# A change to a kernel

A Trainium2 kernel in Tile for eight cores. Each change is traced through the code before it is run; then its result is given, and at the end why.

## The inputs

From the reference program:

~~~python
kernel_name = 'mk_macaron_d1_jaxref_r8_b7d470'
_drawn_inputs = setup_float32
def setup_float32(seed: int=0):
    np.random.seed(seed)
    _w = jnp.asarray
    def _L0_attn_setup():
        import jax, jax.numpy as jnp
        import numpy as np
        B, T, C = (4, 512, 128)
        H = 16
        D = C // H
        W_SCALE = 0.02
        key = jax.random.key(0)
        ks = jax.random.split(key, 9)
        inp = {'x': jax.random.normal(ks[0], (B, T, C), dtype=jnp.float32)}
        for i, nm in enumerate(['q', 'k', 'v', 'o']):
            inp[f'W{nm}'] = jax.random.normal(ks[1 + i], (C, C), dtype=jnp.float32) * W_SCALE
            inp[f'b{nm}'] = jnp.zeros((C,), dtype=jnp.float32)
        return inp
    _L0_attn_in = _L0_attn_setup()
    def _L0_ffn_setup():
        import jax, jax.numpy as jnp
        import numpy as np
        E = 8
        K = 2
        CAP_FACTOR = 1.0
        key = jax.random.key(0)
        k0, k1, k2, k3 = jax.random.split(key, 4)
        B, S, M, H = (4, 256, 128, 512)
        x = jax.random.normal(k0, (B, S, M), jnp.float32)
        wg = jax.random.normal(k1, (M, E), jnp.float32) * 0.02
        w1 = jax.random.normal(k2, (E, M, H), jnp.float32) * 0.02
        b1 = jnp.zeros((E, H), jnp.float32)
        w2 = jax.random.normal(k3, (E, H, M), jnp.float32) * 0.02
        b2 = jnp.zeros((E, M), jnp.float32)
        return {'x': x, 'wg': wg, 'w1': w1, 'b1': b1, 'w2': w2, 'b2': b2}
    _L0_ffn_in = _L0_ffn_setup()
    _d = {'L0_attn_x': _L0_attn_in['x'], 'L0_attn_Wq': _L0_attn_in['Wq'], 'L0_attn_bq': _L0_attn_in['bq'], 'L0_attn_Wk': _L0_attn_in['Wk'], 'L0_attn_bk': _L0_attn_in['bk'], 'L0_attn_Wv': _L0_attn_in['Wv'], 'L0_attn_bv': _L0_attn_in['bv'], 'L0_attn_Wo': _L0_attn_in['Wo'], 'L0_attn_bo': _L0_attn_in['bo'], 'L0_ffn_wg': _L0_ffn_in['wg'], 'L0_ffn_w1': _L0_ffn_in['w1'], 'L0_ffn_b1': _L0_ffn_in['b1'], 'L0_ffn_w2': _L0_ffn_in['w2'], 'L0_ffn_b2': _L0_ffn_in['b2']}
    _x0 = _d['L0_attn_x']
    _d['L0_attn_x'] = jax.random.normal(jax.random.fold_in(jax.random.key(0), 1), (8, 512, 128), dtype=_x0.dtype)
    del _x0
    return _d
def setup_float32(seed=0):
    import zlib
    import numpy as np
    out = dict(_drawn_inputs(seed))
    spreads = {'L0_attn_bq': (0.0, 2.0),
     'L0_attn_bk': (0.0, 2.0),
     'L0_attn_bv': (0.0, 0.369),
     'L0_attn_bo': (0.0, 0.1),
     'L0_ffn_b1': (0.0, 0.381),
     'L0_ffn_b2': (0.0, 0.1)}
    factors = {'L0_attn_Wq': 37.826, 'L0_attn_Wk': 23.844, 'L0_attn_Wv': 8.0}
    for name, (base, spread) in spreads.items():
        noise = np.random.default_rng([zlib.crc32(name.encode()), seed]).standard_normal(out[name].shape)
        drawn = base * np.exp(spread * noise) if base else spread * noise
        out[name] = jnp.asarray(drawn.astype(out[name].dtype))
    for name, factor in factors.items():
        out[name] = (out[name] * factor).astype(out[name].dtype)
    return out
def setup_inputs():
    return {k: jnp.asarray(v).astype(jnp.bfloat16) for k, v in setup_float32(0).items()}
~~~

## The kernel

This version passes the check below.

~~~python
import ml_dtypes
import numpy as np
import concourse.bass as bass
from concourse import mybir
from concourse.kernels.custom_comms.mesh import tile_mesh_allgather_device
BF = mybir.dt.bfloat16
F32 = mybir.dt.float32
ALU = mybir.AluOpType
ACTF = mybir.ActivationFunctionType
AX = mybir.AxisListType
GROUPS = [list(range(8))]
CAP = 1024.0
def input_shard_spec():
    return {"L0_attn_x": (("core_a", "core_b", "hbm"), None, None)}
def bc(ap, axis, n):
    a = ap.unsqueeze(axis)
    shape = list(a.shape)
    shape[axis] = n
    return a.to_broadcast(shape)
def kernel(tc, ins, outs):
    nc = tc.nc
    x, out = ins["L0_attn_x"], outs[0]
    p = np.arange(128)
    ident = np.eye(128)
    lstr = (p[:, None] < p[None, :]).astype(np.float64)
    blk16 = ((p[:, None] // 8) == np.arange(16)[None, :]).astype(np.float64)
    bmask = ((p[:, None] // 8) == (p[None, :] // 8)).astype(np.float64)
    fold = np.eye(128)
    fold[127, :] = -1.0
    fold[:, 127] = 0.0
    ctab = nc.inline_tensor(
        np.concatenate([ident, fold, lstr, bmask, blk16], 1).astype(ml_dtypes.bfloat16), name="ctab"
    )
    lt = np.zeros((8, 8, 128), np.float32)
    for me in range(8):
        lt[me, :me, :] = 1.0
    ltab = nc.inline_tensor(lt.astype(ml_dtypes.bfloat16), name="ltab")
    with (
        tc.sbuf_pool(name="const", bufs=1) as cp,
        tc.sbuf_pool(name="work", bufs=1) as wp,
        tc.sbuf_pool(name="hp", bufs=8) as hp,
        tc.sbuf_pool(name="xgp", bufs=3) as xgp,
        tc.psum_pool(name="pu", bufs=2) as pu,
        tc.psum_pool(name="py", bufs=1) as py,
        tc.psum_pool(name="pm", bufs=3) as pm,
    ):
        x_bf = cp.tile([128, 4, 128], BF, name="x_bf")
        xr = x[:, :, :].rearrange("b (p j) c -> p (b j) c", p=128)
        ct = cp.tile([128, 528], BF, name="ct")
        wg = cp.tile([128, 8], BF, name="wg")
        w1r = cp.tile([128, 8, 512], BF, name="w1r")
        w1 = cp.tile([128, 8, 512], BF, name="w1")
        w2 = cp.tile([128, 8, 4, 128], BF, name="w2")
        wraw = cp.tile([128, 4, 128], BF, name="wraw")
        w1v = ins["L0_ffn_w1"][:, :, :].rearrange("e c h -> c e h")
        w2v = ins["L0_ffn_w2"][:, :, :].rearrange("e (p k) c -> p e k c", k=4)
        nc.sync.dma_start(out=x_bf[:, 0:2, :], in_=xr[:, 0:2, :])
        nc.scalar.dma_start(out=x_bf[:, 2:4, :], in_=xr[:, 2:4, :])
        nc.sync.dma_start(out=ct[:], in_=ctab[:, :])
        nc.scalar.dma_start(out=wg[:], in_=ins["L0_ffn_wg"][:, :])
        nc.scalar.preload_act_table_set("natural_log_exp_and_others")
        for i in range(4):
            e = slice(2 * i, 2 * i + 2)
            nc.sync.dma_start(out=w1r[:, e, :], in_=w1v[:, e, :])
        idn, fld, lst, bm, b16 = ct[:, 0:128], ct[:, 128:256], ct[:, 256:384], ct[:, 384:512], ct[:, 512:528]
        pid = nc.gpsimd.partition_id()
        lme = cp.tile([8, 128], BF, name="lme")
        nc.gpsimd.dma_start(out=lme[:], in_=ltab[bass.ds(pid, 1), :, :].rearrange("o r p -> (o r) p"))
        b2s = cp.tile([8, 128], BF, name="b2s")
        nc.sync.dma_start(out=w1[127:128, :, :], in_=ins["L0_ffn_b1"][:, :].unsqueeze(0))
        nc.sync.dma_start(out=b2s[:], in_=ins["L0_ffn_b2"][:, :])
        nc.sync.dma_start(out=w2[:, 0:2, :, :], in_=w2v[:, 0:2, :, :])
        bkv = cp.tile([2, 256], BF, name="bkv")
        nc.gpsimd.memset(bkv[:, 0:128], 1.0)
        nc.gpsimd.memset(bkv[:, 128:256], 0.0)
        bq2 = cp.tile([2, 128], BF, name="bq2")
        nc.gpsimd.memset(bq2[:], 1.0)
        bo = cp.tile([1, 128], BF, name="bo")
        hold = cp.tile([1, 32], BF, name="hold")
        def late_loads(cnt):
            nc.sync.dma_start(out=hold[:], in_=cnt)
            nc.sync.dma_start(out=w2[:, 2:4, :, :], in_=w2v[:, 2:4, :, :])
            nc.sync.dma_start(out=w2[:, 4:8, :, :], in_=w2v[:, 4:8, :, :])
            for i, n in enumerate("qkvo"):
                nc.sync.dma_start(out=wraw[:, i, :], in_=ins["L0_attn_W" + n][:, :])
            nc.sync.dma_start(out=bkv[0:1, 0:128], in_=ins["L0_attn_bk"][:].unsqueeze(0))
            nc.sync.dma_start(out=bkv[0:1, 128:256], in_=ins["L0_attn_bv"][:].unsqueeze(0))
            nc.sync.dma_start(out=bq2[0:1, :], in_=ins["L0_attn_bq"][:].unsqueeze(0))
            nc.sync.dma_start(out=bo[:], in_=ins["L0_attn_bo"][:].unsqueeze(0))
        junk = cp.tile([128, 512], BF, name="junk")
        nc.vector.memset(junk[:], 1.0)
        one2 = cp.tile([2, 512], BF, name="one2")
        nc.vector.memset(one2[:], 1.0)
        onec = cp.tile([128, 1], BF, name="onec")
        nc.vector.memset(onec[:], 1.0)
        one8 = cp.tile([8, 128], BF, name="one8")
        nc.vector.memset(one8[:], 1.0)
        epsr = cp.tile([1, 8], BF, name="epsr")
        for e in range(8):
            nc.vector.memset(epsr[:, e : e + 1], -1e-7 * e)
        e127 = cp.tile([1, 128], BF, name="e127")
        nc.vector.memset(e127[:], 0.0)
        nc.vector.memset(e127[:, 127:128], 1.0)
        epst = cp.tile([128, 1], F32, name="epst")
        nc.vector.memset(epst[:], 1e-5)
        neg1 = cp.tile([128, 1], F32, name="neg1")
        nc.vector.memset(neg1[:], -1.0)
        H0, H1 = slice(0, 2), slice(2, 4)
        xnf = []
        for i in range(2):
            t = wp.tile([128, 4, 128], BF, name="xnf%d" % i)
            nc.gpsimd.memset(t[:, :, 127:128], 1.0)
            xnf.append(t)
        class Norm:
            def __init__(self, xin, xn, tg, ncol):
                self.xin, self.xn, self.tg, self.ncol = xin, xn, tg, ncol
                self.st = wp.tile([128, 4, 6], F32, name="st" + tg)
                self.mv = wp.tile([128, 4, 2], F32, name="mv" + tg)
                self.lg = wp.tile([128, 4], F32, name="lg" + tg)
                self.rs = wp.tile([128, 4], F32, name="rs" + tg)
                self.xt = wp.tile([128, 4, 128], BF, name="xt" + tg)
            def stats(self, js):
                for j in range(js.start, js.stop):
                    nc.vector.bn_stats(self.st[:, j, :], self.xin[:, j, :])
                for j in range(js.start, js.stop):
                    nc.vector.bn_aggr(self.mv[:, j, :], self.st[:, j, :])
                nc.scalar.activation(self.lg[:, js], self.mv[:, js, 1], ACTF.Ln, bias=epst[:])
                nc.scalar.activation(self.rs[:, js], self.lg[:, js], ACTF.Exp, scale=-0.5)
            def apply(self, js, copy=None):
                n = js.stop - js.start
                tp = pm.tile([128, n, 128], BF, name="tp", tag="m")
                for j in range(js.start, js.stop):
                    nc.vector.tensor_scalar(
                        self.xn[:, j, 0 : self.ncol], self.xin[:, j, 0 : self.ncol],
                        self.mv[:, j, 0:1], self.rs[:, j : j + 1], ALU.subtract, ALU.mult,
                    )
                    nc.tensor.transpose(tp[:, j - js.start, :], self.xn[:, j, :], idn)
                nc.vector.tensor_copy(self.xt[:, js, :], tp[:])
        NE = 3
        DVE_RELU = {(4, 1), (5, 1), (6, 1), (7, 1)}
        class Ffn:
            def __init__(self, xin, nrm, tg, res):
                self.xin, self.xt, self.tg, self.res = xin, nrm.xt, tg, res
                self.w1k = w1[:].rearrange("c e (p k) -> c e k p", k=4)
                self.hs = [None] * 8
                self.xg = {}
                self.mx = wp.tile([128, 4, 8], F32, name="mx" + tg)
                self.acc = wp.tile([128, 4, 128], F32, name="acc" + tg)
                self.lps = None
                self.xflat = self.xt[:].rearrange("c j t -> c (j t)")
            def logits(self, js):
                if self.lps is None:
                    self.lps = pm.tile([128, 4, 8], F32, name="lps" + self.tg, tag="m")
                for j in range(js.start, js.stop):
                    nc.tensor.matmul(self.lps[:, j, :], lhsT=self.xt[:, j, :], rhs=wgf[:, 0:8], start=True, stop=False)
                    nc.tensor.matmul(self.lps[:, j, :], lhsT=self.xt[:, j, :], rhs=wgf[:, 8:16], start=False, stop=True)
                for j in range(js.start, js.stop):
                    nc.vector.max(self.mx[:, j, :], self.lps[:, j, :])
            def counts(self):
                tg, mx = self.tg, self.mx
                M = wp.tile([128, 4, 2, 8], BF, name="M" + tg)
                self.M = M
                nc.vector.tensor_tensor(M[:], bc(self.lps[:], 2, 2), bc(mx[:, :, 0:2], 3, 8), ALU.is_equal)
                Mf = M[:].rearrange("p j k e -> p j (k e)")
                self.Mf = Mf
                cps = pm.tile([1, 2, 16], F32, name="cps", tag="m")
                for i in range(2):
                    nc.tensor.matmul(cps[:], lhsT=onec[:], rhs=Mf[:, 2 * i : 2 * i + 2, :], start=(i == 0), stop=(i == 1))
                cnt = wp.tile([1, 32], BF, name="cnt" + tg)
                nc.vector.tensor_copy(cnt[:], cps[:].rearrange("p i f -> p (i f)"))
                every = wp.tile([8, 32], BF, name="every" + tg)
                self.every, self.cnt = every, cnt
                with tc.collective(replica_groups=GROUPS, shared_outs=[every[:]], sems=1) as cc:
                    (recv,) = cc.sems
                    inc = cc.remote_dma_broadcast_einops(
                        every[:], cnt[:], remote_sem=recv, repeat="R p f -> S (R p) f"
                    )
                    cc.wait_inc(recv, inc, acquire=[every[:]])
            def weights(self):
                tg, mx = self.tg, self.mx
                g = wp.tile([128, 4, 2], F32, name="g" + tg)
                d = wp.tile([128, 4], F32, name="d" + tg)
                ex = wp.tile([128, 4], F32, name="ex" + tg)
                nc.vector.tensor_tensor(d[:], mx[:, :, 1], mx[:, :, 0], ALU.subtract)
                nc.scalar.activation(ex[:], d[:], ACTF.Exp)
                nc.vector.tensor_scalar(d[:], ex[:], 1.0, 2.0, ALU.add, ALU.mult)
                nc.vector.reciprocal(g[:, :, 0], d[:])
                nc.vector.tensor_tensor(g[:, :, 1], g[:, :, 0], ex[:], ALU.mult)
                self.MG = wp.tile([128, 4, 2, 8], F32, name="MG" + tg)
                nc.vector.tensor_tensor(self.MG[:], self.M[:], bc(g[:], 3, 8), ALU.mult)
            def positions(self):
                Mf = self.Mf
                self.pos = pm.tile([128, 4, 16], F32, name="pos", tag="m")
                for j in range(4):
                    nc.tensor.matmul(self.pos[:], lhsT=lst, rhs=bc(Mf[:, j, :], 1, 4), start=(j == 0), stop=False)
                for j in range(3):
                    nc.tensor.matmul(self.pos[:, j + 1 : 4, :], lhsT=idn, rhs=bc(Mf[:, j, :], 1, 3 - j), start=False, stop=False)
            def gates(self):
                tg, every, pos = self.tg, self.every, self.pos
                for i in range(2):
                    nc.tensor.matmul(pos[:], lhsT=lme[:], rhs=bc(every[:, 16 * i : 16 * i + 16], 1, 4), start=False, stop=False)
                    nc.tensor.matmul(
                        pos[:, :, 8:16], lhsT=one8[:], rhs=bc(every[:, 16 * i : 16 * i + 8], 1, 4), start=False, stop=(i == 1)
                    )
                V = wp.tile([128, 4, 16], F32, name="V" + tg)
                nc.vector.scalar_tensor_tensor(
                    V[:], pos[:], CAP, self.MG[:].rearrange("p j k e -> p j (k e)"), ALU.is_lt, ALU.mult
                )
                self.Gb = wp.tile([128, 4, 8], BF, name="Gb" + tg)
                nc.vector.tensor_tensor(self.Gb[:], V[:, :, 0:8], V[:, :, 8:16], ALU.add)
                self.G = wp.tile([128, 4, 8], F32, name="G" + tg)
                nc.vector.tensor_tensor(self.G[:], V[:, :, 0:8], V[:, :, 8:16], ALU.add)
            def gate_rows(self):
                gtp = pm.tile([8, 4, 128], F32, name="gtp", tag="m")
                for j in range(4):
                    nc.tensor.matmul(gtp[:, j, :], lhsT=self.Gb[:, j, :], rhs=idn, start=True, stop=True)
                self.gt = wp.tile([8, 4, 128], BF, name="gt" + self.tg)
                nc.vector.tensor_copy(self.gt[:], gtp[:])
            def gated(self, e):
                gb = pm.tile([128, 4, 128], F32, name="gb", tag="m")
                for j in range(4):
                    nc.tensor.matmul(
                        gb[:, j, :], lhsT=self.Gb[:, j, e : e + 1].to_broadcast([128, 128]), rhs=idn, start=True, stop=True
                    )
                xg = xgp.tile([128, 4, 128], BF, name="xg", tag="xg")
                nc.vector.tensor_tensor(xg[:], gb[:], self.xt[:], ALU.mult)
                self.xg[e] = xg[:].rearrange("c j t -> c (j t)")
            def up(self, e, a):
                if a == 0:
                    self.hs[e] = hp.tile([128, 4, 512], BF, name="h", tag="h")
                ps = pu.tile([128, 2, 512], F32, name="ups", tag="u")
                for i in range(2):
                    nc.tensor.matmul(
                        ps[:, i, :], lhsT=self.w1k[:, e, 2 * a + i, :], rhs=self.xg.get(e, self.xflat), start=True, stop=True
                    )
                h = self.hs[e][:, 2 * a : 2 * a + 2, :]
                if (e, a) in DVE_RELU:
                    nc.vector.tensor_scalar(h, ps[:], 0.0, None, ALU.max)
                else:
                    nc.scalar.activation(h, ps[:], ACTF.Relu)
            def down(self, o, e, j, start, stop):
                for k in range(4):
                    nc.tensor.matmul(
                        o, lhsT=self.hs[e][:, k, 128 * j : 128 * j + 128], rhs=w2[:, e, k, :],
                        start=start and k == 0, stop=stop and k == 3,
                    )
            def early_down(self, e, j):
                if j == 0:
                    self.yp = pm.tile([128, 4, 128], F32, name="yp", tag="m")
                self.down(self.yp[:, j, :], e, j, True, True)
                if j == 3:
                    for i in range(4):
                        nc.vector.scalar_tensor_tensor(
                            self.acc[:, i, :], self.yp[:, i, :], self.G[:, i, e : e + 1],
                            (self.xin if e == 0 else self.acc)[:, i, :], ALU.mult, ALU.add,
                        )
            def add(self, js, y):
                nc.vector.tensor_tensor(self.res[:, js, :], y, self.acc[:, js, :], ALU.add)
            def run(self, after01, after2, after3, extra=lambda u: None):
                todo = []
                def fill(u, n):
                    while todo and n > 0 and todo[0][0] <= u:
                        _, k, fn = todo.pop(0)
                        fn()
                        n -= k
                yt = {}
                def acc_down(y, e, j, start, stop):
                    def fn():
                        if y not in yt:
                            if y == "A":
                                yt[y] = py.tile([128, 2, 128], F32, name="yA", tag="y")
                            else:
                                yt[y] = pm.tile([128, 1, 128], F32, name="y" + y, tag="m")
                        jj = j if y == "A" else 0
                        if start:
                            nc.tensor.matmul(yt[y][:, jj, :], lhsT=self.gt[:, j, :], rhs=b2s[:], start=(jj == 0), stop=False)
                        self.down(yt[y][:, jj, :], e, j, False, stop)
                    return fn
                for u in range(16):
                    e, a = u // 2, u % 2
                    self.up(e, a)
                    extra(u)
                    if u == 0:
                        self.weights()
                    if u == 1:
                        self.positions()
                    if u == 2:
                        self.gates()
                        self.gated(3)
                    if u >= 5 and a == 0 and e + 2 < 8:
                        self.gated(e + 2)
                    if u == 5:
                        self.gated(4)
                    if u == 8:
                        self.gate_rows()
                    if a == 1:
                        if e < NE:
                            for j in range(4):
                                todo.append((u + 2, 4, (lambda e=e, j=j: self.early_down(e, j))))
                        elif e < 7:
                            for j in range(2):
                                todo.append((u + 2, 4, acc_down("A", e, j, e == NE, False)))
                    if u >= 3:
                        fill(u, 8)
                fill(99, 999)
                for e in range(NE, 7):
                    acc_down("C", e, 2, e == NE, False)()
                for e in range(NE, NE + 2):
                    acc_down("D", e, 3, e == NE, False)()
                for j in range(2):
                    acc_down("A", 7, j, False, j == 1)()
                self.add(H0, yt["A"][:])
                after01()
                acc_down("C", 7, 2, False, True)()
                self.add(slice(2, 3), yt["C"][:])
                for e in range(NE + 2, 8):
                    acc_down("D", e, 3, False, e == 7)()
                after2()
                self.add(slice(3, 4), yt["D"][:])
                after3()
        ENG = {mybir.EngineType.SP, mybir.EngineType.PE, mybir.EngineType.Activation, mybir.EngineType.DVE}
        with tc.manual_schedule(engines=ENG):
            def keep_warm(n):
                warm = py.tile([128, 512], F32, name="warm", tag="y")
                for i in range(n):
                    nc.tensor.matmul(warm[:], lhsT=junk[:, 0:128], rhs=junk[:], start=True, stop=True)
            keep_warm(6)
            n1 = Norm(x_bf, xnf[0], "1", 127)
            n1.stats(H0)
            n1.stats(H1)
            wgp = pm.tile([128, 8], F32, name="wgp", tag="m")
            nc.tensor.matmul(wgp[:], lhsT=e127[:], rhs=epsr[:], start=True, stop=False)
            nc.tensor.matmul(wgp[:], lhsT=fld, rhs=wg[:], start=False, stop=True)
            wgf = cp.tile([128, 16], BF, name="wgf")
            x1 = wp.tile([128, 4, 128], F32, name="x1")
            f1 = Ffn(x_bf, n1, "1", x1)
            def fold_w1(e, on_act):
                wps = pm.tile([128, 512], F32, name="wps", tag="m")
                nc.tensor.matmul(wps[:], lhsT=fld, rhs=w1r[:, e, :], start=True, stop=True)
                if on_act:
                    nc.scalar.activation(w1[0:127, e, :], wps[0:127, :], ACTF.Copy)
                else:
                    nc.vector.tensor_copy(w1[0:127, e, :], wps[0:127, :])
            n1.apply(H0)
            nc.vector.tensor_copy(wgf[:, 0:8], wgp[:])
            nc.vector.tensor_tensor(wgf[:, 8:16], wgp[:], wgf[:, 0:8], ALU.subtract)
            n1.apply(H1)
            fold_w1(0, True)
            fold_w1(1, True)
            f1.logits(H0)
            f1.logits(H1)
            f1.counts()
            late_loads(f1.cnt[:])
            fold_w1(2, True)
            keep_warm(4)
            def fold_rest(u):
                if u == 0:
                    fold_w1(3, False)
                if u == 1:
                    fold_w1(4, False)
                if u in (4, 5, 6):
                    fold_w1(u + 1, True)
            xn2 = wp.tile([128, 4, 128], BF, name="xn2")
            n2 = Norm(x1, xn2, "2", 128)
            xt2 = n2.xt
            fq = wp.tile([128, 512], BF, name="fq")
            eq = wp.tile([128, 512], F32, name="eq")
            rq = wp.tile([128, 512], F32, name="rq")
            fk = wp.tile([128, 4, 128], BF, name="fk")
            ek = wp.tile([128, 4, 128], F32, name="ek")
            rk = wp.tile([128, 4, 128], F32, name="rk")
            vv = wp.tile([128, 4, 144], BF, name="vv")
            nc.gpsimd.memset(vv[:, :, 128:144], 1.0)
            wt = cp.tile([128, 4, 128], BF, name="wt")
            def prep_attn():
                wps = pm.tile([128, 4, 128], BF, name="wtp", tag="m")
                for i in range(4):
                    nc.tensor.transpose(wps[:, i, :], wraw[:, i, :], idn)
                nc.scalar.activation(wt[:], wps[:], ACTF.Copy)
            kq = {}
            def project(js):
                n = js.stop - js.start
                kps = pu.tile([128, n, 256], F32, name="kps", tag="u")
                for i in range(n):
                    j = js.start + i
                    nc.tensor.matmul(kps[:, i, :], lhsT=one2[:, 0:128], rhs=bkv[:], start=True, stop=False)
                    nc.tensor.matmul(kps[:, i, :], lhsT=xt2[:, j, :], rhs=wt[:, 1:3, :].rearrange("c w o -> c (w o)"), start=False, stop=True)
                qps = pm.tile([128, 128 * n], F32, name="qps", tag="m")
                nc.tensor.matmul(qps[:], lhsT=bq2[:], rhs=one2[:, 0 : 128 * n], start=True, stop=False)
                nc.tensor.matmul(qps[:], lhsT=wt[:, 0, :], rhs=xt2[:, js, :].rearrange("c j t -> c (j t)"), start=False, stop=True)
                kq[js.start] = kps, qps
            def phi1(js):
                kps, qps = kq[js.start]
                ts = slice(128 * js.start, 128 * js.stop)
                nc.vector.tensor_scalar(rk[:, js, :], kps[:, :, 0:128], 1.0, None, ALU.min)
                nc.scalar.activation(ek[:, js, :], rk[:, js, :], ACTF.Exp, bias=neg1[:])
            def phi2(js):
                kps, qps = kq[js.start]
                ts = slice(128 * js.start, 128 * js.stop)
                nc.scalar.activation(vv[:, js, 0:128], kps[:, :, 128:256], ACTF.Copy)
                nc.vector.tensor_tensor(fk[:, js, :], ek[:, js, :], kps[:, :, 0:128], ALU.max)
                nc.scalar.activation(rq[:, ts], qps[:], ACTF.Relu, bias=1.0, scale=-1.0)
                nc.scalar.activation(eq[:, ts], rq[:, ts], ACTF.Exp, scale=-1.0)
            def phi3(js):
                kps, qps = kq[js.start]
                ts = slice(128 * js.start, 128 * js.stop)
                nc.vector.tensor_tensor(fq[:, ts], eq[:, ts], qps[:], ALU.max)
            def f1_a01():
                n2.stats(H0)
                prep_attn()
            def f1_a2():
                n2.stats(slice(2, 3))
                n2.apply(H0)
            def f1_a3():
                n2.stats(slice(3, 4))
                project(H0)
                phi1(H0)
                n2.apply(H1)
                phi2(H0)
                keep_warm(4)
                project(H1)
                phi1(H1)
                phi3(H0)
                phi2(H1)
            f1.run(f1_a01, f1_a2, f1_a3, fold_rest)
            kv = pm.tile([128, 144], F32, name="kv", tag="m")
            keep_warm(4)
            for j in range(4):
                nc.tensor.matmul(kv[:], lhsT=fk[:, j, :], rhs=vv[:, j, :], start=(j == 0), stop=(j == 3))
            kvm = wp.tile([128, 144], BF, name="kvm")
            nc.vector.tensor_tensor(kvm[:], kv[:], ct[:, 384:528], ALU.mult)
            phi3(H1)
            keep_warm(2)
            o = wp.tile([128, 4, 128], BF, name="o")
            den = wp.tile([128, 4, 16], F32, name="den")
            rden = wp.tile([128, 4, 16], F32, name="rden")
            ot = wp.tile([128, 4, 128], BF, name="ot")
            x2 = wp.tile([128, 4, 128], F32, name="x2")
            n3 = Norm(x2, xnf[1], "3", 127)
            x3 = wp.tile([128, 4, 128], BF, name="x3")
            f2 = Ffn(x2, n3, "3", x3)
            nps, aps = {}, {}
            for js in (H0, H1):
                nps[js.start] = pu.tile([128, 2, 144], F32, name="nps", tag="u")
                for i in range(2):
                    j = js.start + i
                    nc.tensor.matmul(nps[js.start][:, i, :], lhsT=fq[:, 128 * j : 128 * j + 128], rhs=kvm[:], start=True, stop=True)
            keep_warm(4)
            otps = {}
            for js in (H0, H1):
                np_ = nps[js.start]
                nc.vector.tensor_scalar(den[:, js, :], np_[:, :, 128:144], 1e-6, None, ALU.max)
                nc.vector.reciprocal(rden[:, js, :], den[:, js, :])
                nc.vector.tensor_tensor(
                    o[:, js, :].rearrange("p j (h e) -> p j h e", h=16),
                    np_[:, :, 0:128].rearrange("p j (h e) -> p j h e", h=16),
                    bc(rden[:, js, :], 3, 8),
                    ALU.mult,
                )
                otp = pm.tile([128, 2, 128], BF, name="otp", tag="m")
                for i in range(2):
                    j = js.start + i
                    nc.tensor.transpose(otp[:, i, :], o[:, j, :], idn)
                nc.scalar.activation(ot[:, js, :], otp[:], ACTF.Copy)
                keep_warm(2)
                ap_ = pm.tile([128, 2, 128], F32, name="aps", tag="m")
                aps[js.start] = ap_
                for i in range(2):
                    j = js.start + i
                    nc.tensor.matmul(ap_[:, i, :], lhsT=one2[0:1, 0:128], rhs=bo[:], start=True, stop=False)
                    nc.tensor.matmul(ap_[:, i, :], lhsT=ot[:, j, :], rhs=wt[:, 3, :], start=False, stop=True)
            keep_warm(4)
            for js in (H0, H1):
                nc.vector.tensor_tensor(x2[:, js, :], aps[js.start][:], x1[:, js, :], ALU.add)
                n3.stats(js)
            keep_warm(4)
            n3.apply(H0)
            n3.apply(H1)
            f2.logits(H0)
            keep_warm(2)
            f2.logits(H1)
            f2.counts()
            keep_warm(2)
            f2.run(lambda: None, lambda: None, lambda: None)
        every = cp.tile([128, 8, 512], BF, name="gath")
        tile_mesh_allgather_device(
            tc, every[:], x3[:].rearrange("p j c -> p (j c)"), "R p f -> S p R f", replica_groups=GROUPS
        )
        nc.sync.dma_start(out=out[:, :, :].rearrange("r (p j) c -> p r (j c)", p=128), in_=every[:])
~~~

## The check

Each version is built for the chip and then run in the instruction-level simulator with its race detector on. The run must end, and the outputs must be finite and agree with the reference within bounds. A version can fail by a data race, a semaphore race, a deadlock, NaN or inf, wrong values, a read of memory that it has not written, or a refusal by the build. The simulator fills memory that was never written with NaN and refuses most reads of bytes that still belong to an earlier tile. Tile gives a tile its slot at its first write; tiles of one tag take their slots in the order in which the code first writes them, while other ready work may be reordered; a deadlock over slots is found when the kernel is built.

## Change 1, to the kernel above

~~~diff
--- before.py
+++ after.py
@@ -38,11 +38,11 @@
     with (
         tc.sbuf_pool(name="const", bufs=1) as cp,
         tc.sbuf_pool(name="work", bufs=1) as wp,
-        tc.sbuf_pool(name="hp", bufs=8) as hp,
-        tc.sbuf_pool(name="xgp", bufs=3) as xgp,
+        tc.sbuf_pool(name="hp", bufs=5) as hp,
+        tc.sbuf_pool(name="prp", bufs=4) as prp,
         tc.psum_pool(name="pu", bufs=2) as pu,
-        tc.psum_pool(name="py", bufs=1) as py,
-        tc.psum_pool(name="pm", bufs=3) as pm,
+        tc.psum_pool(name="py", bufs=2) as py,
+        tc.psum_pool(name="pm", bufs=2) as pm,
     ):
         x_bf = cp.tile([128, 4, 128], BF, name="x_bf")
         xr = x[:, :, :].rearrange("b (p j) c -> p (b j) c", p=128)
@@ -126,28 +126,34 @@
                     nc.vector.bn_aggr(self.mv[:, j, :], self.st[:, j, :])
                 nc.scalar.activation(self.lg[:, js], self.mv[:, js, 1], ACTF.Ln, bias=epst[:])
                 nc.scalar.activation(self.rs[:, js], self.lg[:, js], ACTF.Exp, scale=-0.5)
-            def apply(self, js, copy=None):
-                n = js.stop - js.start
-                tp = pm.tile([128, n, 128], BF, name="tp", tag="m")
+            def normalise(self, js):
                 for j in range(js.start, js.stop):
                     nc.vector.tensor_scalar(
                         self.xn[:, j, 0 : self.ncol], self.xin[:, j, 0 : self.ncol],
                         self.mv[:, j, 0:1], self.rs[:, j : j + 1], ALU.subtract, ALU.mult,
                     )
+            def transpose(self, js, on_act=False):
+                n = js.stop - js.start
+                tp = pm.tile([128, n, 128], BF, name="tp", tag="m")
+                for j in range(js.start, js.stop):
                     nc.tensor.transpose(tp[:, j - js.start, :], self.xn[:, j, :], idn)
-                nc.vector.tensor_copy(self.xt[:, js, :], tp[:])
-        NE = 3
-        DVE_RELU = {(4, 1), (5, 1), (6, 1), (7, 1)}
+                if on_act:
+                    nc.scalar.activation(self.xt[:, js, :], tp[:], ACTF.Copy)
+                else:
+                    nc.vector.tensor_copy(self.xt[:, js, :], tp[:])
+            def apply(self, js, on_act=False):
+                self.normalise(js)
+                self.transpose(js, on_act)
         class Ffn:
-            def __init__(self, xin, nrm, tg, res):
+            def __init__(self, xin, nrm, tg, res, dve_relu):
                 self.xin, self.xt, self.tg, self.res = xin, nrm.xt, tg, res
                 self.w1k = w1[:].rearrange("c e (p k) -> c e k p", k=4)
-                self.hs = [None] * 8
-                self.xg = {}
+                self.hs = {}
+                self.dve_relu = dve_relu
+                self.ys = {}
                 self.mx = wp.tile([128, 4, 8], F32, name="mx" + tg)
                 self.acc = wp.tile([128, 4, 128], F32, name="acc" + tg)
                 self.lps = None
-                self.xflat = self.xt[:].rearrange("c j t -> c (j t)")
             def logits(self, js):
                 if self.lps is None:
                     self.lps = pm.tile([128, 4, 8], F32, name="lps" + self.tg, tag="m")
@@ -206,124 +212,95 @@
                 nc.vector.scalar_tensor_tensor(
                     V[:], pos[:], CAP, self.MG[:].rearrange("p j k e -> p j (k e)"), ALU.is_lt, ALU.mult
                 )
+                self.G = wp.tile([128, 4, 8], F32, name="G" + tg)
+                nc.vector.tensor_tensor(self.G[:], V[:, :, 0:8], V[:, :, 8:16], ALU.add)
                 self.Gb = wp.tile([128, 4, 8], BF, name="Gb" + tg)
                 nc.vector.tensor_tensor(self.Gb[:], V[:, :, 0:8], V[:, :, 8:16], ALU.add)
-                self.G = wp.tile([128, 4, 8], F32, name="G" + tg)
-                nc.vector.tensor_tensor(self.G[:], V[:, :, 0:8], V[:, :, 8:16], ALU.add)
-            def gate_rows(self):
+            def bias2(self):
                 gtp = pm.tile([8, 4, 128], F32, name="gtp", tag="m")
                 for j in range(4):
                     nc.tensor.matmul(gtp[:, j, :], lhsT=self.Gb[:, j, :], rhs=idn, start=True, stop=True)
-                self.gt = wp.tile([8, 4, 128], BF, name="gt" + self.tg)
-                nc.vector.tensor_copy(self.gt[:], gtp[:])
-            def gated(self, e):
-                gb = pm.tile([128, 4, 128], F32, name="gb", tag="m")
+                gt = wp.tile([8, 4, 128], BF, name="gt" + self.tg)
+                nc.scalar.activation(gt[:], gtp[:], ACTF.Copy)
+                bps = pm.tile([128, 4, 128], F32, name="bps", tag="m")
                 for j in range(4):
-                    nc.tensor.matmul(
-                        gb[:, j, :], lhsT=self.Gb[:, j, e : e + 1].to_broadcast([128, 128]), rhs=idn, start=True, stop=True
-                    )
-                xg = xgp.tile([128, 4, 128], BF, name="xg", tag="xg")
-                nc.vector.tensor_tensor(xg[:], gb[:], self.xt[:], ALU.mult)
-                self.xg[e] = xg[:].rearrange("c j t -> c (j t)")
-            def up(self, e, a):
-                if a == 0:
-                    self.hs[e] = hp.tile([128, 4, 512], BF, name="h", tag="h")
-                ps = pu.tile([128, 2, 512], F32, name="ups", tag="u")
-                for i in range(2):
-                    nc.tensor.matmul(
-                        ps[:, i, :], lhsT=self.w1k[:, e, 2 * a + i, :], rhs=self.xg.get(e, self.xflat), start=True, stop=True
-                    )
-                h = self.hs[e][:, 2 * a : 2 * a + 2, :]
-                if (e, a) in DVE_RELU:
-                    nc.vector.tensor_scalar(h, ps[:], 0.0, None, ALU.max)
+                    nc.tensor.matmul(bps[:, j, :], lhsT=gt[:, j, :], rhs=b2s[:], start=True, stop=True)
+                nc.vector.tensor_tensor(self.acc[:], bps[:], self.xin[:], ALU.add)
+            def up(self, u):
+                hf, e = u // 8, u % 8
+                h = hp.tile([128, 4, 256], BF, name="h", tag="h")
+                self.hs[u] = h
+                ps = pu.tile([128, 4, 256], F32, name="ups", tag="u")
+                rhs = self.xt[:, 2 * hf : 2 * hf + 2, :].rearrange("c j t -> c (j t)")
+                for k in range(4):
+                    nc.tensor.matmul(ps[:, k, :], lhsT=self.w1k[:, e, k, :], rhs=rhs, start=True, stop=True)
+                if u == 15:
+                    nc.scalar.activation(h[:, 0:2, :], ps[:, 0:2, :], ACTF.Relu)
+                    nc.vector.tensor_scalar(h[:, 2:4, :], ps[:, 2:4, :], 0.0, None, ALU.max)
+                elif u in self.dve_relu:
+                    nc.vector.tensor_scalar(h[:], ps[:], 0.0, None, ALU.max)
                 else:
-                    nc.scalar.activation(h, ps[:], ACTF.Relu)
-            def down(self, o, e, j, start, stop):
-                for k in range(4):
-                    nc.tensor.matmul(
-                        o, lhsT=self.hs[e][:, k, 128 * j : 128 * j + 128], rhs=w2[:, e, k, :],
-                        start=start and k == 0, stop=stop and k == 3,
-                    )
-            def early_down(self, e, j):
-                if j == 0:
-                    self.yp = pm.tile([128, 4, 128], F32, name="yp", tag="m")
-                self.down(self.yp[:, j, :], e, j, True, True)
-                if j == 3:
-                    for i in range(4):
+                    nc.scalar.activation(h[:], ps[:], ACTF.Relu)
+            def down(self, u):
+                hf, e = u // 8, u % 8
+                y = py.tile([128, 2, 128], F32, name="y", tag="y")
+                self.ys[u] = y
+                for j in range(2):
+                    for k in range(4):
+                        nc.tensor.matmul(
+                            y[:, j, :], lhsT=self.hs[u][:, k, 128 * j : 128 * j + 128], rhs=w2[:, e, k, :],
+                            start=(k == 0), stop=(k == 3),
+                        )
+            def combine(self, u):
+                hf, e = u // 8, u % 8
+                js = slice(2 * hf, 2 * hf + 2)
+                y = self.ys[u]
+                if e == 7:
+                    for i in range(2):
+                        j = 2 * hf + i
                         nc.vector.scalar_tensor_tensor(
-                            self.acc[:, i, :], self.yp[:, i, :], self.G[:, i, e : e + 1],
-                            (self.xin if e == 0 else self.acc)[:, i, :], ALU.mult, ALU.add,
+                            self.res[:, j, :], y[:, i, :], self.G[:, j, e : e + 1], self.acc[:, j, :], ALU.mult, ALU.add
                         )
-            def add(self, js, y):
-                nc.vector.tensor_tensor(self.res[:, js, :], y, self.acc[:, js, :], ALU.add)
-            def run(self, after01, after2, after3, extra=lambda u: None):
-                todo = []
-                def fill(u, n):
-                    while todo and n > 0 and todo[0][0] <= u:
-                        _, k, fn = todo.pop(0)
-                        fn()
-                        n -= k
-                yt = {}
-                def acc_down(y, e, j, start, stop):
-                    def fn():
-                        if y not in yt:
-                            if y == "A":
-                                yt[y] = py.tile([128, 2, 128], F32, name="yA", tag="y")
-                            else:
-                                yt[y] = pm.tile([128, 1, 128], F32, name="y" + y, tag="m")
-                        jj = j if y == "A" else 0
-                        if start:
-                            nc.tensor.matmul(yt[y][:, jj, :], lhsT=self.gt[:, j, :], rhs=b2s[:], start=(jj == 0), stop=False)
-                        self.down(yt[y][:, jj, :], e, j, False, stop)
-                    return fn
+                else:
+                    pr = prp.tile([128, 2, 128], F32, name="pr", tag="pr")
+                    nc.vector.tensor_tensor(pr[:], y[:], bc(self.G[:, js, e], 2, 128), ALU.mult)
+                    if u == 0:
+                        self.first = pr
+                    else:
+                        self.gather(js, pr)
+            def gather(self, js, pr):
+                nc.gpsimd.tensor_tensor(self.acc[:, js, :], self.acc[:, js, :], pr[:], ALU.add)
+            def run(self, hook):
                 for u in range(16):
-                    e, a = u // 2, u % 2
-                    self.up(e, a)
-                    extra(u)
-                    if u == 0:
+                    if u != 0:
+                        self.up(u)
+                    hook(u, 0)
+                    if u == 1:
                         self.weights()
-                    if u == 1:
                         self.positions()
                     if u == 2:
                         self.gates()
-                        self.gated(3)
-                    if u >= 5 and a == 0 and e + 2 < 8:
-                        self.gated(e + 2)
-                    if u == 5:
-                        self.gated(4)
-                    if u == 8:
-                        self.gate_rows()
-                    if a == 1:
-                        if e < NE:
-                            for j in range(4):
-                                todo.append((u + 2, 4, (lambda e=e, j=j: self.early_down(e, j))))
-                        elif e < 7:
-                            for j in range(2):
-                                todo.append((u + 2, 4, acc_down("A", e, j, e == NE, False)))
-                    if u >= 3:
-                        fill(u, 8)
-                fill(99, 999)
-                for e in range(NE, 7):
-                    acc_down("C", e, 2, e == NE, False)()
-                for e in range(NE, NE + 2):
-                    acc_down("D", e, 3, e == NE, False)()
-                for j in range(2):
-                    acc_down("A", 7, j, False, j == 1)()
-                self.add(H0, yt["A"][:])
-                after01()
-                acc_down("C", 7, 2, False, True)()
-                self.add(slice(2, 3), yt["C"][:])
-                for e in range(NE + 2, 8):
-                    acc_down("D", e, 3, False, e == 7)()
-                after2()
-                self.add(slice(3, 4), yt["D"][:])
-                after3()
+                    if u == 3:
+                        self.bias2()
+                        self.gather(H0, self.first)
+                    if u >= 2:
+                        self.down(u - 2)
+                        self.combine(u - 2)
+                    hook(u, 1)
+                for u in (14, 15):
+                    self.down(u)
+                    self.combine(u)
+                    hook(u + 2, 1)
         ENG = {mybir.EngineType.SP, mybir.EngineType.PE, mybir.EngineType.Activation, mybir.EngineType.DVE}
         with tc.manual_schedule(engines=ENG):
             def keep_warm(n):
                 warm = py.tile([128, 512], F32, name="warm", tag="y")
                 for i in range(n):
                     nc.tensor.matmul(warm[:], lhsT=junk[:, 0:128], rhs=junk[:], start=True, stop=True)
+            def tick_over(n):
+                warm = py.tile([128, 512], F32, name="warm", tag="y")
+                for i in range(n):
+                    nc.tensor.matmul(warm[:, 0:128], lhsT=junk[:, 0:128], rhs=junk[:, 0:128], start=True, stop=True)
             keep_warm(6)
             n1 = Norm(x_bf, xnf[0], "1", 127)
             n1.stats(H0)
@@ -331,9 +308,10 @@
             wgp = pm.tile([128, 8], F32, name="wgp", tag="m")
             nc.tensor.matmul(wgp[:], lhsT=e127[:], rhs=epsr[:], start=True, stop=False)
             nc.tensor.matmul(wgp[:], lhsT=fld, rhs=wg[:], start=False, stop=True)
+            tick_over(2)
             wgf = cp.tile([128, 16], BF, name="wgf")
             x1 = wp.tile([128, 4, 128], F32, name="x1")
-            f1 = Ffn(x_bf, n1, "1", x1)
+            f1 = Ffn(x_bf, n1, "1", x1, (10, 12, 14))
             def fold_w1(e, on_act):
                 wps = pm.tile([128, 512], F32, name="wps", tag="m")
                 nc.tensor.matmul(wps[:], lhsT=fld, rhs=w1r[:, e, :], start=True, stop=True)
@@ -341,25 +319,25 @@
                     nc.scalar.activation(w1[0:127, e, :], wps[0:127, :], ACTF.Copy)
                 else:
                     nc.vector.tensor_copy(w1[0:127, e, :], wps[0:127, :])
-            n1.apply(H0)
+            n1.normalise(H0)
+            n1.normalise(H1)
             nc.vector.tensor_copy(wgf[:, 0:8], wgp[:])
             nc.vector.tensor_tensor(wgf[:, 8:16], wgp[:], wgf[:, 0:8], ALU.subtract)
-            n1.apply(H1)
+            n1.transpose(H0, True)
+            tick_over(2)
+            n1.transpose(H1)
+            f1.logits(H0)
             fold_w1(0, True)
-            fold_w1(1, True)
-            f1.logits(H0)
             f1.logits(H1)
+            f1.up(0)
             f1.counts()
             late_loads(f1.cnt[:])
-            fold_w1(2, True)
-            keep_warm(4)
+            fold_w1(1, False)
             def fold_rest(u):
                 if u == 0:
-                    fold_w1(3, False)
-                if u == 1:
-                    fold_w1(4, False)
-                if u in (4, 5, 6):
-                    fold_w1(u + 1, True)
+                    fold_w1(2, False)
+                if 1 <= u <= 5:
+                    fold_w1(u + 2, False)
             xn2 = wp.tile([128, 4, 128], BF, name="xn2")
             n2 = Norm(x1, xn2, "2", 128)
             xt2 = n2.xt
@@ -405,26 +383,34 @@
                 kps, qps = kq[js.start]
                 ts = slice(128 * js.start, 128 * js.stop)
                 nc.vector.tensor_tensor(fq[:, ts], eq[:, ts], qps[:], ALU.max)
-            def f1_a01():
-                n2.stats(H0)
-                prep_attn()
-            def f1_a2():
-                n2.stats(slice(2, 3))
-                n2.apply(H0)
-            def f1_a3():
-                n2.stats(slice(3, 4))
-                project(H0)
-                phi1(H0)
-                n2.apply(H1)
-                phi2(H0)
-                keep_warm(4)
-                project(H1)
-                phi1(H1)
-                phi3(H0)
-                phi2(H1)
-            f1.run(f1_a01, f1_a2, f1_a3, fold_rest)
+            def hook1(u, ph):
+                if ph == 0:
+                    fold_rest(u)
+                    return
+                if u == 9:
+                    n2.stats(H0)
+                    prep_attn()
+                if u == 10:
+                    n2.normalise(H0)
+                if u == 11:
+                    n2.transpose(H0)
+                    project(H0)
+                if u == 12:
+                    phi1(H0)
+                if u == 13:
+                    phi2(H0)
+                if u == 14:
+                    phi3(H0)
+            f1.run(hook1)
+            n2.stats(H1)
+            keep_warm(4)
+            n2.apply(H1)
+            keep_warm(2)
+            project(H1)
+            phi1(H1)
+            phi2(H1)
+            keep_warm(4)
             kv = pm.tile([128, 144], F32, name="kv", tag="m")
-            keep_warm(4)
             for j in range(4):
                 nc.tensor.matmul(kv[:], lhsT=fk[:, j, :], rhs=vv[:, j, :], start=(j == 0), stop=(j == 3))
             kvm = wp.tile([128, 144], BF, name="kvm")
@@ -438,7 +424,7 @@
             x2 = wp.tile([128, 4, 128], F32, name="x2")
             n3 = Norm(x2, xnf[1], "3", 127)
             x3 = wp.tile([128, 4, 128], BF, name="x3")
-            f2 = Ffn(x2, n3, "3", x3)
+            f2 = Ffn(x2, n3, "3", x3, (4, 7, 10, 12, 14))
             nps, aps = {}, {}
             for js in (H0, H1):
                 nps[js.start] = pu.tile([128, 2, 144], F32, name="nps", tag="u")
@@ -475,13 +461,12 @@
                 n3.stats(js)
             keep_warm(4)
             n3.apply(H0)
+            f2.logits(H0)
+            f2.up(0)
             n3.apply(H1)
-            f2.logits(H0)
-            keep_warm(2)
             f2.logits(H1)
             f2.counts()
-            keep_warm(2)
-            f2.run(lambda: None, lambda: None, lambda: None)
+            f2.run(lambda u, ph: None)
         every = cp.tile([128, 8, 512], BF, name="gath")
         tile_mesh_allgather_device(
             tc, every[:], x3[:].rearrange("p j c -> p (j c)"), "R p f -> S p R f", replica_groups=GROUPS
~~~

### Trace

1. The hunks in order.
- Pools: `hp` 8→5, `xgp` replaced by `prp` with 4, `py` 1→2, `pm` 3→2; `pu` stays 2.
- Norm: `apply` is split into `normalise` and `transpose`, the latter optionally copying on ScalarE.
- Ffn constructor: `dve_relu` is added, `hs` and `ys` are dicts; `xg` and `xflat` go.
- `gates` swaps G and Gb; `bias2` replaces `gate_rows`.
- `up`, `down`, `combine` and `gather` now work per (half, expert), u = 0..15; `run` takes `hook`.
- `tick_over` added; the prologue is reordered; folds of w1 move mostly to VectorE.
- `hook1` spreads n2 and attention H0 work over u = 9..14; the H1 work follows the run.
- Second FFN: `f2.up(0)` moves before `n3.apply(H1)`.

2. Do the PSUM banks fit? `ups` is [128,4,256] F32: 4*256*4 = 4096 bytes, two banks, two slots, four banks. `py`: the largest tile is `warm` at 2048 bytes, two banks. `pm`: `gtp`, `bps`, `wps` at 2048 bytes, two banks. 4+2+2 = 8, exactly the eight banks in the Trainium skill's PSUM page. SBUF: `hp` falls from 8*4096 to 5*2048 bytes, `xgp` frees 3*1024 and `prp` takes 4*1024. That shrinks overall.

3. Are matmul outputs legal? `ps[:, k, :]` is 256 fp32, 1024 bytes, so k=0,1 lie in the first bank and k=2,3 in the second. Each is a single `start=True, stop=True` matmul; a start clears bits and not data, so the neighbour's finished values survive. `y[:, j, :]`: all four k of j=0 end before j=1 starts, so no two groups are open together in the bank. `bps` and `gtp` are single-matmul groups. `pos` keeps its old chain: starts in `positions`, ends in `gates`; another `pm` tile written between them has its own bank.

4. Prologue, `pm` with two slots. `wgp` takes one, `tp` H0 the other. `tp` H1 needs a release: the two `wgf` operations reading `wgp` precede it on VectorE, and PE's `tick_over` is in `py`. `lps` follows the ScalarE copy of `tp` H0, `wps` follows the VectorE copy of `tp` H1. `f1.logits(H1)` writes the same `lps`. `cps` needs only the release of `wps`, by the ScalarE copy in `fold_w1(0, True)`. No circle there.

5. Is every w1 slice folded before use? `up(0)` reads e=0 after `fold_w1(0, True)`. `up(1)` comes after `fold_w1(1, False)`. At u=0 e=2 is folded, at u=1 e=3, at u=5 e=7; `up(7)` comes at u=7. Row 127 comes from the DMA of b1. `up(0)` uses only `xt[:, 0:2]`, so in f2 it runs before H1 is normalised without reading anything unwritten.

6. Loop by hand. u=0: no `up` (already called), fold 2. u=1: `up(1)`, fold 3, weights, positions. u=2: `up(2)`, fold 4 in the slot beside `pos`, then gates, which reads `every`; `down(0)` and `combine(0)` set `self.first` after G is written. u=3: `bias2` writes the whole `acc` from `bps` and `xin`, then `gather(H0, self.first)`, then unit 1. A middle trip, u=9: `down(7)`, and e==7 writes `res` for j=0,1 from `y`, G and `acc`, which holds experts 0..6. u=10: unit 8, e=0 of H1, is gathered directly into `acc`, already initialised. The tail handles 14 and 15; unit 15 writes j=2,3. Each expert enters once per half.

7. New operands. `self.G[:, js, e]` is [128,2]; `bc(...,2,128)` gives [128,2,128], matching `y`. The instruction has one PSUM tensor, `y`, and one SBUF tensor: legal for VectorE. `bias2`'s add also has one PSUM input. `gather` runs on GpSimd with `acc` and `pr`, both SBUF, so the ban on GpSimd in PSUM is respected. Is the GpSimd chain on `acc` safe between successive gathers? The read of `acc` in each `gather` after the previous one's write is a tracked dependency, and so is the e==7 VectorE read.

8. Buffer lifetimes. h(u) lives from u to u+2: three of five slots. y(u) ends at `combine(u)`, in the same trip, against two slots. pr(0) waits until u=3 while pr(1) is written after it: four slots suffice. No `keep_warm` sits inside the run.

9. Question: does `kps` H0 starve `up`? At u=11 `project(H0)` takes a `pu` slot, held until `phi2` at u=13, which comes after `up(13)`. On ScalarE relu 13 precedes phi2. So `up(13)` must not need the slot of `kps`. The other slot was used by `up(12)`, whose VectorE relu is issued before, so it becomes free. Slots are taken from the free pool at first write, so `up(13)` gets that one. Only a strict rotation would close a circle: `up(13)` on `kps`, `kps` on phi2, phi2 behind relu 13. What is stated is a free pool, so no circle, though the margin is one slot. After u=13 both rotate again.

10. `qps` H0 holds a `pm` slot from u=11 to phi3 at u=14. No other `pm` tile is written from u=12 to u=14. Before: `wtp` at u=9 is freed by the ScalarE copy, `tp` at u=11 by the VectorE copy. After the run: `tp` H1, `qps` H1, `kv`. `qps` H1 stays until `phi3(H1)`, after `kvm`; `kv` takes the other slot once `tp` is read. That works.

11. Output projection with two `pm` slots: `otp` 0, `aps` 0 (held to the x2 add), `otp` 1, `aps` 1. `otp` 1 takes the slot of `otp` 0, and `aps` 1 takes it after the ScalarE copy of `otp` 1. Even waiting for `aps` 0 would end, since the x2 add of H0 does not depend on `aps` 1. Then `tp`, `lps`, `tp` fit in two.

12. Bank conflict at u=15: ScalarE reads `ps[:, 0:2, :]`, bytes 0..2047, and VectorE `ps[:, 2:4, :]`, bytes 2048..4095. The Trainium skill's collision rule concerns one bank and quadrant; these are different banks. `kps` and `qps` readers on two engines are ordered per bank by Tile.

13. Values. Gating moved from the input to the output of the down projection: G is nonnegative, and relu(g·z)=g·relu(z), so the sum is equal. The b1 row enters through the ones column of `xn`, ungated, then scaled by G at the end; b2 enters as gate times b2s in `bias2`. G stays F32, so rounding does not grow. `n2.stats(H0)` follows `combine(7)`, `n2.stats(H1)` follows the run, and `phi3(H0)` and `phi3(H1)` both still precede the `nps` matmuls that read `fq`.

14. Weighing: no fault found. The riskiest new access is `up(13)` into `pu` while `kps` H0 is still held; the VectorE relu of u=12 in `elif u in self.dve_relu` frees the slot it needs. Should that fail, a build-time deadlock would come first. The forecast is a pass.

Verdict before the run: it passes the check (chance of passing: 82 in 100).

### Result

The version passed the check.

## Why change 1 passed

A near version read memory that it had not written, or went out of bounds:

~~~text
concourse.bass_interp.WorkerFailure: Worker process crashed during simulation: 1 (exit code 1), 2 (exit code 1), 3 (exit code 1), 4 (exit code 1), 5 (exit code 1), 6 (exit code 1), 7 (exit code 1), 8 (exit code 1)
Worker 1 raised RuntimeError: Attempt to read data for sbuf tensor acc1_209 (id: 37) accessed memory that's uninitialized
(The other workers' errors are in this exception's `raised`, and on stderr.)
~~~

From that version to this one:

~~~diff
--- before.py
+++ after.py
@@ -265,5 +265,10 @@
                     pr = prp.tile([128, 2, 128], F32, name="pr", tag="pr")
                     nc.vector.tensor_tensor(pr[:], y[:], bc(self.G[:, js, e], 2, 128), ALU.mult)
-                    nc.gpsimd.tensor_tensor(self.acc[:, js, :], self.acc[:, js, :], pr[:], ALU.add)
+                    if u == 0:
+                        self.first = pr
+                    else:
+                        self.gather(js, pr)
+            def gather(self, js, pr):
+                nc.gpsimd.tensor_tensor(self.acc[:, js, :], self.acc[:, js, :], pr[:], ALU.add)
             def run(self, hook):
                 for u in range(16):
@@ -276,9 +281,10 @@
                     if u == 2:
                         self.gates()
+                    if u == 3:
+                        self.bias2()
+                        self.gather(H0, self.first)
                     if u >= 2:
                         self.down(u - 2)
                         self.combine(u - 2)
-                    if u == 3:
-                        self.bias2()
                     hook(u, 1)
                 for u in (14, 15):
~~~

Units 0 to 6 and 8 to 14 add their gated products into `self.acc`, units 7 and 15 read it for `res`, and the sum starts only in `bias2`, whose `nc.vector.tensor_tensor(self.acc[:], bps[:], self.xin[:], ALU.add)` is the first write of `acc`. `bias2` runs at u == 3, while `combine(0)` runs at u == 2, so the place to break is an add that reads `acc` too early.

The near version had that fault. Its `combine(0)` issued `nc.gpsimd.tensor_tensor(self.acc[:, js, :], self.acc[:, js, :], pr[:], ALU.add)` at u == 2, and `combine(1)` came before `self.bias2()` at u == 3. The message names `acc1_209` as uninitialized. It does not name the instruction; in code order the add of unit 0 is the first access of `acc`, and it reads what it adds to. Tile orders conflicting accesses, such as these to `acc`, in the order in which the code writes them, so no dependency could put the later `bias2` first. Had the read been let through, `bias2` would also have overwritten both products.

Here `if u == 0: self.first = pr` holds the product back. At u == 3 the order is `self.bias2()`, `self.gather(H0, self.first)`, then `combine(1)`. Its own `prp` slot keeps the product alive meanwhile. Unit 8 and later find both halves of `acc` written. The deciding rule comes from the check and the message: memory must be written before it is read.

On a chip. No chip run of this version is shown, and a pass in the simulator leaves that open.

The trace in hindsight. The forecast was right. Step 6 decided it, with "`bias2` writes the whole `acc` from `bps` and `xin`, then `gather(H0, self.first)`, then unit 1", although step 14 ranked the `pu` slot of `up(13)` above this access.

Step 13 is false in part: "Gating moved from the input to the output of the down projection". For experts 3 to 7 the old gate scaled the input of the up projection, in `gated`; experts 0 to 2 were already scaled after the down projection, by `self.G[:, i, e : e + 1]` in `early_down`. The sum is still equal.

Step 9's doubt is settled: the build found no circle over `kps` and `up(13)`. No step rested on left-out lines.

To carry over. When an accumulator's initial write is moved into a pipelined loop, list every read-modify-write of it in code order and check that the initialising write precedes the first one; a product made earlier must be held in its own live buffer until then.
